# A change to a kernel

A Trainium2 kernel in Tile. Each change is traced through the code before it is run; then its result is given, and at the end why.

## The inputs

From the reference program:

~~~python
kernel_name = 'mk_adaln_d1_jaxref_r4_a8c630'
_drawn_inputs = setup_inputs
def setup_inputs(seed: int=0):
    np.random.seed(seed)
    _w = jnp.asarray
    def _L0_attn_setup():
        import jax, jax.numpy as jnp
        import numpy as np
        B, S, DIM = (2, 512, 256)
        H, DH = (16, 64)
        WIN = 128
        key = jax.random.key(seed)
        k1, k2, k3 = jax.random.split(key, 3)
        x = jax.random.normal(k1, (B, S, DIM), dtype=jnp.float32)
        Wqkv = jax.random.normal(k2, (DIM, 3 * H * DH), dtype=jnp.float32) * DIM ** (-0.5)
        Wout = jax.random.normal(k3, (H * DH, DIM), dtype=jnp.float32) * (H * DH) ** (-0.5)
        return {'x': x, 'Wqkv': Wqkv, 'Wout': Wout}
    _L0_attn_in = _L0_attn_setup()
    def _L0_ffn_setup():
        import math
        import jax, jax.numpy as jnp
        import numpy as np
        B, L, D, FF, E, K = (4, 512, 256, 1024, 8, 2)
        CAPACITY_FACTOR = 1.25
        T = B * L
        CAP = math.ceil(CAPACITY_FACTOR * T * K / E)
        key = jax.random.key(seed)
        ks = jax.random.split(key, 7)
        return {'h': jax.random.normal(ks[0], (B, L, D), dtype=jnp.float32), 'gate_w': 0.02 * jax.random.normal(ks[1], (E, D), dtype=jnp.float32), 'gate_b': jnp.zeros((E,), dtype=jnp.float32), 'W1': 0.02 * jax.random.normal(ks[2], (E, D, FF), dtype=jnp.float32), 'b1': jnp.zeros((E, FF), dtype=jnp.float32), 'W2': 0.02 * jax.random.normal(ks[3], (E, FF, D), dtype=jnp.float32), 'b2': jnp.zeros((E, D), dtype=jnp.float32)}
    _L0_ffn_in = _L0_ffn_setup()
    _L0_c = _w((lambda *s: np.random.randn(*s).astype(np.float32) * 0.05)(2, 256))
    _L0_wmod = _w((lambda *s: np.random.randn(*s).astype(np.float32) * 0.05)(256, 6 * 256) * 256 ** (-0.5))
    _d = {'L0_attn_x': _L0_attn_in['x'], 'L0_attn_Wqkv': _L0_attn_in['Wqkv'], 'L0_attn_Wout': _L0_attn_in['Wout'], 'L0_ffn_gate_w': _L0_ffn_in['gate_w'], 'L0_ffn_gate_b': _L0_ffn_in['gate_b'], 'L0_ffn_W1': _L0_ffn_in['W1'], 'L0_ffn_b1': _L0_ffn_in['b1'], 'L0_ffn_W2': _L0_ffn_in['W2'], 'L0_ffn_b2': _L0_ffn_in['b2'], 'L0_c': _L0_c, 'L0_wmod': _L0_wmod}
    _x0 = _d['L0_attn_x']
    _d['L0_attn_x'] = jax.random.normal(jax.random.fold_in(jax.random.key(seed), 1), (2, 2048, 256), dtype=_x0.dtype)
    del _x0
    return _d
def setup_inputs(seed=0):
    import zlib
    import numpy as np
    out = dict(_drawn_inputs(seed))
    spreads = {'L0_ffn_gate_b': (0.0, 0.8), 'L0_ffn_b1': (0.0, 0.8), 'L0_ffn_b2': (0.0, 0.8)}
    factors = {'L0_ffn_gate_w': 5.811, 'L0_ffn_W1': 7.522, 'L0_ffn_W2': 6.024}
    for name, (base, spread) in spreads.items():
        noise = np.random.default_rng([zlib.crc32(name.encode()), seed]).standard_normal(out[name].shape)
        drawn = base * np.exp(spread * noise) if base else spread * noise
        out[name] = jnp.asarray(drawn.astype(out[name].dtype))
    for name, factor in factors.items():
        out[name] = (out[name] * factor).astype(out[name].dtype)
    return out
~~~

## The kernel

This version passes the check below. Parts that the changes do not touch are left out, as marked.

~~~python
from contextlib import ExitStack
import concourse.bass as bass
import concourse.tile as tile
from concourse import mybir
from concourse._compat import with_exitstack
from concourse.masks import make_identity
FP = mybir.dt.float32
FR = mybir.dt.float32r
I32 = mybir.dt.int32
AF = mybir.ActivationFunctionType
ALU = mybir.AluOpType
AX = mybir.AxisListType
PSUM = bass.MemoryType.PSUM
DRAM = bass.MemoryType.DRAM
P = 128
EPS = 1e-5
MASKED = -1e30
LOG_TINY = -87.33654
BIG = 3.0e38
@with_exitstack
def adaln_block_kernel(
    ctx: ExitStack,
# ... lines 23 to 35 left out
):
    nc = tc.nc
    B, S, D = x.shape
    DH = 64
    H = wqkv.shape[1] // 3 // DH
    HD = H * DH
    E, _, FF = w1.shape
    CAP = 640
    KC = 2
    BUF = KC * CAP
    NSLOT = E * BUF
    T = B * S
    NT = T // P
    ND = D // P
    NP = H // 2
    NF = FF // P
    NB = BUF // P
    SBT = 2
    NG = NT // SBT
    GPB = S // P // SBT
    TS = SBT * P
    EARLY = 4 * P
    WIDE = 6
    QSCALE = DH ** -0.5
    ROW = D + 2 + B * E
    TOK = D
    WGT = D + 2
    xf = x.rearrange("b s d -> (b s) d")
    of = out.rearrange("b s d -> (b s) d")
    dram = ctx.enter_context(tc.tile_pool(name="dram", bufs=1, space=DRAM))
    xbuf = dram.tile([NSLOT, ROW], FP, name="xbuf", tag="xbuf")
    const = ctx.enter_context(tc.tile_pool(name="const", bufs=1))
    bigw = ctx.enter_context(tc.tile_pool(name="bigw", bufs=1))
    stage = ctx.enter_context(tc.tile_pool(name="stage", bufs=2))
    ring = {}
    def bank(name, shape=(P, 512)):
        return ring["pool"].tile(list(shape), FP, tag="ring", name=name, bufs=ring["bufs"])
    ident = const.tile([P, P], FP, name="ident")
    gbr = const.tile([P, B, D], FP, name="gbr")
    rowd = dram.tile([B, 4, D], FP, name="rowd", tag="rowd")
    b1T = const.tile([P, E * NF], FP, name="b1T")
    tri = const.tile([P, P], FP, name="tri")
    ones = const.tile([P, P], FP, name="ones")
    gwT = const.tile([P, ND, E], FP, name="gwT")
    gbias = const.tile([P, E], FP, name="gbias")
    rev = const.tile([P, E], FP, name="rev")
    pref = const.tile([P, NT + 1, KC, E], FP, name="pref")
    tokid = const.tile([P, NT], I32, name="tokid")
    shift = const.tile([P, 1], FP, name="shift")
    fill = const.tile([P, E], I32, name="fill")
    eps = const.tile([P, SBT], FP, name="eps")
    mhalf = const.tile([P, SBT], FP, name="mhalf")
    xp = ctx.enter_context(tc.tile_pool(name="xp", bufs=3))
    cl = ctx.enter_context(tc.tile_pool(name="close", bufs=2))
    small = ctx.enter_context(tc.tile_pool(name="small", bufs=3))
    rows = {}
    def load_rows(b):
        rows["at"] = cl.tile([P, 3, D], FP, tag="rows", name=f"rows_{b}", bufs=1)
        nc.sync.dma_start(
            out=rows["at"].rearrange("p i d -> p (i d)"),
            in_=rowd[b : b + 1, 0:3, :].rearrange("a i d -> a (i d)").to_broadcast([P, 3 * D]),
        )
    def split(hi, lo, raw, scale=None, eng=nc.vector, keep=False):
        if scale is None:
            parts = [nc.scalar.copy(hi, raw), eng.tensor_tensor(lo, raw, hi, ALU.subtract)]
            for p in parts if keep else ():
                tc.keep_in_program_order(p)
        else:
            nc.scalar.mul(hi, raw, scale)
            nc.vector.scalar_tensor_tensor(lo, raw, scale, hi, ALU.mult, ALU.subtract)
    def load_split(hi, lo, src, shape, name, scale=None, pool=stage, eng=nc.vector, keep=False):
        raw = pool.tile(shape, FP, tag="raw", name=f"raw_{name}", bufs=2)
        nc.sync.dma_start(out=raw, in_=src)
        split(hi, lo, raw, scale, eng, keep)
    def load_expert(e, pool, tag):
        w = pool.tile([P, 2, ND * FF + NF * D], FR, tag=tag, name=f"we_{e}", bufs=1)
        wa = w[:, :, 0 : ND * FF].rearrange("p a (k f) -> p a k f", k=ND)
        wb = w[:, :, ND * FF :].rearrange("p a (k d) -> p a k d", k=NF)
        def pieces():
            for i in range(2):
                s = slice(i * FF // 2, (i + 1) * FF // 2)
                load_split(
                    wa[:, 0, :, s], wa[:, 1, :, s], w1[e, :, s].rearrange("(k p) f -> p k f", p=P),
                    [P, ND, FF // 2], f"w1_{e}_{i}", keep=e > 0, eng=nc.gpsimd if e == 1 else nc.vector,
                )
                yield
            for i in range(2):
                s = slice(i * NF // 2, (i + 1) * NF // 2)
                load_split(
                    wb[:, 0, s, :], wb[:, 1, s, :],
                    w2[e, i * FF // 2 : (i + 1) * FF // 2, :].rearrange("(k p) d -> p k d", p=P),
                    [P, NF // 2, D], f"w2_{e}_{i}", keep=e > 0,
                )
                yield
        return wa, wb, pieces()
    attn = ExitStack()
    aw = attn.enter_context(tc.tile_pool(name="attn_w", bufs=1))
    wq = bigw.tile([P, 2, ND, 3 * HD], FR, tag="big", name="wq")
    wo = aw.tile([P, 2, NP, D], FR, name="wo")
    after = aw.tile([P, P], FP, name="after")
    within = aw.tile([P, P], I32, name="within")
    kr = aw.tile([P, 2, NP, 2 * SBT, P], FR, name="kr")
    cols = aw.tile([P, 2, ND, B], FP, name="cols")
    def load_x(g):
        xg = xp.tile([P, SBT, D], FP, tag="x", name=f"x_{g}")
        nc.sync.dma_start(
            out=xg, in_=xf[g * TS : (g + 1) * TS, :].rearrange("(t p) d -> p t d", p=P)
        )
        return xg
    wk = attn.enter_context(tc.tile_pool(name="work", bufs=2, reuse_waits="tile"))
    psa = attn.enter_context(tc.tile_pool(name="psa", bufs=2, space=PSUM, reuse_waits="tile"))
    ring.update(pool=psa, bufs=6)
    def norm_stats(src, name):
        mv = small.tile([P, SBT, 2], FP, tag="mv", name=f"mv_{name}")
        for t in range(SBT):
            st = small.tile([P, 6], FP, tag="st", name=f"st_{name}_{t}")
            nc.vector.bn_stats(st, src[:, t, :])
            nc.vector.bn_aggr(mv[:, t, :], st)
        ve = small.tile([P, SBT], FP, tag="ve", name=f"ve_{name}")
        nc.gpsimd.tensor_tensor(ve, mv[:, :, 1], eps, ALU.add)
        rs = small.tile([P, SBT], FP, tag="rs", name=f"rs_{name}")
        nc.gpsimd.tensor_tensor(rs, ve, mhalf, ALU.pow)
        return mv, rs
    def passes(out_, pairs, start=True, stop=True, **kw):
        last = len(pairs) - 1
        for n, ((ah, al), (bh, bl)) in enumerate(pairs):
            for i, (a, b) in enumerate(((ah, bh), (ah, bl), (al, bh))):
                nc.tensor.matmul(
                    out=out_, lhsT=a, rhs=b,
                    start=start and n == 0 and i == 0,
                    stop=stop and n == last and i == 2, **kw,
                )
    qs, vs, xs, hs = {}, {}, {}, {}
    def norm(g):
        b = g // GPB
        xg = xs[g]
        mv, rs = norm_stats(xg, f"a{g}")
        yield
        z = wk.tile([P, SBT, D], FP, tag="t2", name=f"z_{g}")
        for t in range(SBT):
            nc.vector.tensor_scalar(
                z[:, t, :], xg[:, t, :], mv[:, t, 0:1], rs[:, t : t + 1],
                ALU.subtract, ALU.mult,
            )
        yield
        tp = bank(f"tp_h{g}")
        for k in range(ND):
            for t in range(SBT):
                nc.tensor.transpose(
                    tp[:, k * TS + t * P : k * TS + (t + 1) * P], z[:, t, k * P : (k + 1) * P], ident
                )
        hT = wk.tile([P, ND, TS], FP, tag="t2", name=f"hT_{g}")
        for k in range(ND):
            nc.vector.tensor_scalar(
                hT[:, k, :], tp[:, k * TS : (k + 1) * TS],
                cols[:, 1, k, b : b + 1], cols[:, 0, k, b : b + 1], ALU.mult, ALU.add,
            )
        yield
        hh = wk.tile([P, ND, TS], FR, tag="hh", name=f"hh_{g}")
        hl = wk.tile([P, ND, TS], FR, tag="hl", name=f"hl_{g}")
        nc.scalar.copy(hh, hT)
        yield
        nc.vector.tensor_tensor(hl, hT, hh, ALU.subtract)
        hs[g] = (hh, hl)
        yield
    def project_qk(g, p2, i):
        hh, hl = hs[g]
        slot = (g % 2) * SBT
        pq = bank(f"pq_{g}_{p2}_{i}")
        for j in range(2):
            f = slice(i * HD + (2 * p2 + j) * P, i * HD + (2 * p2 + j + 1) * P)
            passes(
                pq[:, j * TS : (j + 1) * TS],
                [
                    ((wq[:, 0, k, f], wq[:, 1, k, f]), (hh[:, k, :], hl[:, k, :]))
                    for k in range(ND)
                ],
            )
        if i == 0:
            qh = wk.tile([P, 2, TS], FR, tag="qh", name=f"qh_{g}_{p2}")
            ql = wk.tile([P, 2, TS], FR, tag="ql", name=f"ql_{g}_{p2}")
            qs[g, p2] = (qh, ql)
            src, dh, dl = pq.rearrange("p (j t) -> p j t", j=2), qh, ql
        else:
            src = pq.rearrange("p (j t n) -> p j t n", j=2, t=SBT)
            dh, dl = (kr[:, n, 2 * p2 : 2 * p2 + 2, slot : slot + SBT, :] for n in range(2))
        return dh, dl, src
    def part(dh, dl, src):
        nc.scalar.copy(dh, src)
        nc.vector.tensor_tensor(dl, src, dh, ALU.subtract)
    def project_v(g, t, hf):
        hh, hl = hs[g]
        pv = bank(f"pv_{g}_{t}_{hf}")
        f = slice(2 * HD + hf * 512, 2 * HD + (hf + 1) * 512)
        passes(
            pv,
            [
                (
                    (hh[:, k, t * P : (t + 1) * P], hl[:, k, t * P : (t + 1) * P]),
                    (wq[:, 0, k, f], wq[:, 1, k, f]),
                )
                for k in range(ND)
            ],
        )
        v = wl.tile([P, 512], FP, tag=f"v{t}{hf}", name=f"v_{g}_{t}_{hf}", bufs=1 + t)
        nc.scalar.copy(v, pv)
        vs[g, t, hf] = v
    first = norm(0)
    with tc.tile_pool(name="setup", bufs=1) as sp:
        cr = sp.tile([B * ND, P], FP, name="cr")
        nc.sync.dma_start(out=cr, in_=c.rearrange("b (k p) -> (b k) p", p=P))
        xs[0] = load_x(0)
        wm = sp.tile([P, ND, 6 * D], FP, name="wm")
        wmv = wmod.rearrange("(k p) f -> p k f", p=P)
        nc.sync.dma_start(out=wm[:, :, 0 : 2 * D], in_=wmv[:, :, 0 : 2 * D])
        gw = sp.tile([E, D], FP, name="gw")
        nc.scalar.dma_start(out=gw, in_=gate_w)
        b1r = sp.tile([E * NF, P], FP, name="b1r")
# ... lines 254 to 263 left out
        zero = sp.tile([P, P], FP, name="zero")
# ... lines 265 to 269 left out
        wf = sp.tile([P, P], FP, name="wf")
# ... lines 271 to 275 left out
        irev = sp.tile([P, E], I32, name="irev")
# ... lines 277 to 283 left out
        sg = sp.tile([B * ND, P], FP, name="sg")
        nc.scalar.activation(sg, cr, AF.Exp, scale=-1.0)
# ... lines 286 to 290 left out
        scT = sp.tile([P, B, ND], FP, name="scT")
# ... lines 292 to 309 left out
        for _ in first:
# ... lines 311 to 339 left out
        wide4 = sp.tile([B, 4, D], FP, name="wide4")
        sgn = sp.tile([B, D], FP, name="sgn")
        mag = sp.tile([B, D], FP, name="mag")
# ... lines 343 to 368 left out
        blank = stage.tile([P, ROW], FP, tag="raw", name="blank")
        nc.gpsimd.memset(blank, 0.0)
        nc.gpsimd.memset(blank[:, TOK : TOK + 1].bitcast(I32), 2 * T)
    def clear(i):
        for r0 in range(i * BUF, (i + 1) * BUF, CAP):
            tc.keep_in_program_order(
                nc.scalar.dma_start(
                    out=xbuf[r0 : r0 + CAP, :].rearrange("(p n) d -> p n d", p=P),
                    in_=blank.rearrange("p (a d) -> p a d", a=1).to_broadcast([P, CAP // P, ROW]),
                )
            )
    wl = attn.enter_context(tc.tile_pool(name="work_late", bufs=2, reuse_waits="tile"))
    early = attn.enter_context(tc.tile_pool(name="early", bufs=1, reuse_waits="tile"))
    def key_blocks(g, t):
        own = (g % 2) * SBT + t
        before = (own - 1) % (2 * SBT)
        if before < own:
            return slice(before, own + 1), 0
        return slice(own, before + 1, before - own), 1
    scs, pms, mxs, dens, pTs, avs = {}, {}, {}, {}, {}, {}
    def scores(g, hp):
        first = g % GPB == 0
# ... lines 391 to 408 left out
    def pack(g, hp):
        sc = scs.pop((g, hp))
        pm = wk.tile([P, 2, SBT, P], FP, tag="pm", name=f"pm_{g}_{hp}", bufs=4)
        first = g % GPB == 0
# ... lines 413 to 429 left out
    def maximum(g, hp):
        mx = small.tile([P, 2, SBT], FP, tag="mx", name=f"mx_{g}_{hp}")
        nc.vector.tensor_reduce(
            mx.rearrange("p h t -> p (h t)"), pms[g, hp].rearrange("p h t k -> p (h t) k"), AX.X,
            ALU.max, negate=True,
        )
        mxs[g, hp] = mx
    def exps(g, hp, tiles):
        pm, mx = pms[g, hp], mxs[g, hp]
        if (g, hp) not in dens:
            dens[g, hp] = small.tile([P, 2, SBT], FP, tag="den", name=f"den_{g}_{hp}", bufs=4)
        den = dens[g, hp]
        for i in tiles:
            h, t = divmod(i, SBT)
            nc.scalar.activation(
                pm[:, h, t, :], pm[:, h, t, :], AF.Exp, bias=mx[:, h, t : t + 1],
                accum_out=den[:, h, t : t + 1],
            )
    def normalize(g, hp):
        pm, den = pms[g, hp], dens.pop((g, hp))
        rd = small.tile([P, 2, SBT], FP, tag="rd", name=f"rd_{g}_{hp}")
        nc.vector.reciprocal(rd, den)
        pmv = pm.rearrange("p h t k -> p (h t) k")
        nc.gpsimd.tensor_tensor(
            pmv, pmv,
            rd.rearrange("p h (t a) -> p (h t) a", a=1).to_broadcast([P, 2 * SBT, P]),
            ALU.mult,
        )
    tps = {}
    def turn(g, hp):
        pm = pms.pop((g, hp))
        tp = bank(f"tp_{g}_{hp}", (P, 2, SBT, P))
        for h in range(2):
            for t in range(SBT):
                nc.tensor.transpose(tp[:, h, t, :], pm[:, h, t, :], ident)
        tps[g, hp] = tp
    def unpack(g, hp):
        t0 = 1 if g % GPB == 0 else 0
        n = SBT - t0
        pT = wl.tile([P, 2, SBT, 2, P], FP, tag="pT", name=f"pT_{g}_{hp}")
# ... lines 470 to 480 left out
    def values(g, hp):
        pT = pTs.pop((g, hp))
        nm = f"{g}_{hp}"
        av = bank(f"av_{nm}", (P, TS))
        hf = hp // (NP // 2)
        f0 = (hp % (NP // 2)) * P
        parts = [(vs[g, 0, hf], P, 3 * P, 0), (vs[g, 1, hf], 3 * P, 4 * P, P)]
        if g % GPB:
            parts.append((vs[g - 1, 1, hf], 0, P, 0))
        for n, (v, lo, hi, q0) in enumerate(parts):
            for h in range(2):
                nc.tensor.matmul(
                    out=av[h * DH : (h + 1) * DH, q0 : q0 + hi - lo],
                    lhsT=v[:, f0 + h * DH : f0 + (h + 1) * DH],
                    rhs=pT[:, h, lo:hi],
                    start=(n == 0), stop=(n == len(parts) - 1), skip_group_check=True,
                )
        ah = wl.tile([P, TS], FR, tag="ah", name=f"ah_{nm}")
        al = wl.tile([P, TS], FR, tag="al", name=f"al_{nm}")
        avs[g, hp] = (ah, al)
        part(ah, al, av)
    pos = {}
    placed = []
    def out_project(g, hp):
        ah, al = avs.pop((g, hp))
        if hp == 0:
            pos[g] = psa.tile([P, SBT, D], FP, tag="po", name=f"po_{g}")
        for t in range(SBT):
            s = slice(t * P, (t + 1) * P)
            passes(
                pos[g][:, t, :],
                [((ah[:, s], al[:, s]), (wo[:, 0, hp, :], wo[:, 1, hp, :]))],
                start=(hp == 0 and t == 0), stop=(hp == NP - 1), skip_group_check=True,
            )
    def close(g):
        b = g // GPB
        j0 = g * SBT
        late = g >= NG - 2
        adder = nc.vector if late else nc.gpsimd
        po, xg = pos.pop(g), xs.pop(g)
        def wide2(a):
            return a.rearrange("p (t d) -> p t d", t=1).to_broadcast([P, SBT, D])
        h2 = cl.tile([P, SBT, ROW], FP, tag="h2", name=f"h2_{g}")
        hd = h2[:, :, 0:D]
        nc.vector.tensor_tensor(hd, po, wide2(rows["at"][:, 0, :]), ALU.mult)
# ... lines 526 to 537 left out
        adder.tensor_tensor(hd, hd, wide2(rows["at"][:, 2, :]), ALU.mult)
        adder.tensor_tensor(hd, hd, wide2(rows["at"][:, 1, :]), ALU.add)
# ... lines 540 to 552 left out
        h2T = cl.tile([P, SBT * ND, P], FP, tag="h2T", name=f"h2T_{g}", bufs=1)
# ... lines 554 to 562 left out
        lg = small.tile([P, SBT, E], FP, tag="lg", name=f"lg_{g}")
# ... lines 564 to 567 left out
        def tile3(name):
            return small.tile([P, SBT, E], FP, tag=name, name=f"{name}_{g}", bufs=2)
        def tile2(name, n=SBT):
            return small.tile([P, n], FP, tag=name, name=f"{name}_{g}", bufs=2)
        def wide(a):
            return a.rearrange("p (t a) -> p t a", a=1).to_broadcast([P, SBT, E])
# ... lines 574 to 582 left out
        oh = small.tile([P, SBT, KC, E], FP, tag="oh", name=f"oh_{g}")
        pick = small.tile([P, SBT, KC], FP, tag="pick", name=f"pick_{g}")
# ... lines 585 to 590 left out
            first = tile2("first")
# ... lines 592 to 607 left out
        def totals(j, o):
            nc.tensor.matmul(
                out=cnt[:, o : o + KC * E], lhsT=ones,
                rhs=pref[:, j, :, :].rearrange("p k e -> p (k e)"), start=True, stop=True,
            )
            both = small.tile([P, KC, E], FP, tag="both", name=f"both_{g}_{o}", bufs=2)
            nc.vector.tensor_scalar(
                both.rearrange("p k e -> p (k e)"), cnt[:, o : o + KC * E], float(CAP), None, ALU.min
            )
            total = small.tile([P, E], FP, tag="total", name=f"total_{g}_{o}", bufs=2)
            nc.vector.tensor_tensor(total, both[:, 0, :], both[:, 1, :], ALU.add)
            return total
        if g == NG - 2:
            total = totals(j0, n)
            nc.vector.tensor_scalar(shift, total[:, 0:1], -1.0, float(EARLY), ALU.mult, ALU.add)
            nc.vector.tensor_scalar(shift, shift, 0.0, None, ALU.max)
        nc.tensor.matmul(out=cnt[:, 0:n], lhsT=tri, rhs=ohf, start=True, stop=False)
        nc.tensor.matmul(
            out=cnt[:, 0:n], lhsT=ones,
# ... lines 627 to 638 left out
        pk = pick.rearrange("p t k -> p (t k)")
        def own(counts, name):
            mine = small.tile([P, SBT, KC, E], FP, tag="mine", name=f"{name}_mine_{g}", bufs=2)
            nc.vector.tensor_tensor(mine, counts, oh, ALU.mult)
            r = tile2(name, SBT * KC)
            nc.vector.tensor_reduce(r, mine.rearrange("p t k e -> p (t k) e"), AX.X, ALU.add)
            return r
        kept = small.tile([P, SBT, KC, E], FP, tag="kept", name=f"kept_{g}", bufs=2)
# ... lines 647 to 649 left out
        both = tile3("all")
        nc.vector.tensor_tensor(both, kept[:, :, 0, :], kept[:, :, 1, :], ALU.add)
        pos_ = own(
            both.rearrange("p t (a e) -> p t a e", a=1).to_broadcast([P, SBT, KC, E]), "pos"
        )
        rank = own(cnt[:, 0:n].rearrange("p (t k e) -> p t k e", t=SBT, k=KC), "rank")
        yield
        over = tile2("over", SBT * KC)
        nc.vector.tensor_scalar(over, rank, float(CAP), float(2 * NSLOT), ALU.is_ge, ALU.mult)
        rows_of = NSLOT
        if late:
            rows_of = NSLOT - EARLY
            sel = tile2("sel", SBT * KC)
            nc.vector.tensor_scalar(
                sel, pk, float(E * P), shift[:, 0:1], ALU.is_equal, ALU.mult
            )
            nc.vector.tensor_tensor(pos_, pos_, sel, ALU.add)
        slot = tile2("slot", SBT * KC)
        nc.vector.scalar_tensor_tensor(slot, pk, float(NB), pos_, ALU.mult, ALU.subtract)
        sslot = small.tile([P, SBT * KC], I32, tag="sslot", name=f"sslot_{g}")
        nc.vector.scalar_tensor_tensor(sslot, over, -1.0, slot, ALU.add, ALU.add)
        for t in range(SBT):
            for k in range(KC):
# ... lines 673 to 682 left out
                for other in placed:
                    tc.declare_no_dep(put, other, reason="different rows")
                placed.append(put)
        if g == NG - 1:
            total = totals(NT, n)
            nc.vector.tensor_tensor(total[:, 0:1], total[:, 0:1], shift, ALU.add)
            nc.vector.tensor_copy(fill, total)
    LAG = 2
    items = []
    for e in range(E):
        head = 2 if e == 0 else 4 if e == E - 1 else WIDE
        ends = [0, *range(head, NB + 1, 2)]
        items += [(e, range(lo, hi)) for lo, hi in zip(ends, ends[1:])]
    NI = len(items)
    xts, xTs, hms, yps, b2s = {}, {}, {}, {}, {}
    def narrow(q):
        return q > NI - NB // 2 + 1
    def load_b2(e):
        pool = mp if e else const
        b2s[e] = pool.tile([P, D], FP, tag="b2", name=f"b2_{e}")
        nc.sync.dma_start(out=b2s[e], in_=b2[e : e + 1, :].to_broadcast([P, D]))
    def load_slots(q, more=0):
        e, tiles = items[q]
        hi = items[q + more][1].stop
        m = hi - tiles.start
        if q < 2:
            xt = (cl if q else early).tile([P, m, ROW], FP, tag="xt", name=f"xt_{q}", bufs=1)
        else:
            w = WIDE if m > 4 or not more else 4
            xt = mp.tile([P, w, ROW], FP, tag=f"xt{w}", name=f"xt_{q}", bufs=1 if w == 4 else 2)
        r0 = (E - e) * BUF - hi * P
        nc.sync.dma_start(
            out=xt[:, 0:m, :], in_=xbuf[r0 : r0 + m * P, :].rearrange("(n p) d -> p n d", p=P)
        )
        for i in range(q, q + more + 1):
            t = items[i][1]
            xts[i] = xt[:, hi - t.stop : hi - t.start, :]
    def turn_slots(q, n0):
        tiles = items[q][1]
        if n0 == 0:
            w = len(tiles)
            if q and (w > 2 or items[q - 1][0] == E - 1 and items[q - 1][1].start == 0):
                w = WIDE
            xTs[q] = [
                (mp if q else early).tile([P, ND, w * P], FR, tag=f"xT{i}{w}", name=f"xT{i}_{q}")
                for i in range(2)
            ]
        m = min(2, len(tiles) - n0)
        if m <= 0:
            return
        tp = bank(f"tp_x{q}_{n0}")
        tpv = tp.rearrange("p (d s) -> p d s", d=ND)
        for n in range(m):
            for d in range(ND):
                turned = nc.tensor.transpose(
                    tpv[:, d, n * P : (n + 1) * P], xts[q][:, n0 + n, d * P : (d + 1) * P], ident
                )
                if q > 5:
                    tc.keep_in_program_order(turned)
        s = slice(n0 * P, (n0 + m) * P)
        split(xTs[q][0][:, :, s], xTs[q][1][:, :, s], tpv[:, :, 0 : m * P])
    def first_layer(q, f):
        e, tiles = items[q]
        wa = experts[e][0]
        xh, xl = xTs[q]
        bias = b1T[:, e * NF + f : e * NF + f + 1]
        W = len(tiles) * P
        pool, w, bufs = (mp, WIDE * P, 1) if q else (early, W, 1)
        per = w // W
        if f % per == 0:
            first_layer.at = [
                pool.tile([P, w], FR, tag=f"hm{i}", name=f"hm{i}_{q}_{f}", bufs=2 + bufs)
                for i in range(2)
            ]
        o = (f % per) * W
        hh, hl = (a[:, o : o + W] for a in first_layer.at)
        r = pool.tile([P, w], FP, tag="r", name=f"r_{q}_{f}", bufs=1)
        nw = (W + 511) // 512
        for i in range(nw):
            s = slice(i * W // nw, (i + 1) * W // nw)
            if q:
                ph = pm_.tile([P, 512], FP, tag="ph", name=f"ph_{q}_{f}_{i}", bufs=3)
            else:
                ph = bank(f"ph_{q}_{f}_{i}")
            phv = ph[:, 0 : W // nw]
            passes(
                phv,
                [
                    (
                        (wa[:, 0, d, f * P : (f + 1) * P], wa[:, 1, d, f * P : (f + 1) * P]),
                        (xh[:, d, s], xl[:, d, s]),
                    )
                    for d in range(ND)
                ],
            )
            nc.scalar.activation(hh[:, s], phv, AF.Relu, bias=bias)
            nc.vector.tensor_scalar(r[:, s], phv, bias, 0.0, ALU.add, ALU.max)
        (nc.vector if q else nc.gpsimd).tensor_tensor(hl, r[:, 0:W], hh, ALU.subtract)
        hms[q, f] = (hh, hl)
    def second_layer(q, f, only=None):
        e, tiles = items[q]
        wb = experts[e][1]
        hh, hl = hms[q, f]
        two = 1 if narrow(q) else 2
        if q not in yps:
            if q:
                yps[q] = [
                    pm_.tile([P, 2, D], FP, tag=f"y{i}", name=f"y{i}_{q}")
                    for i in range((len(tiles) + two - 1) // two)
                ]
            else:
                yps[q] = [psa.tile([P, 2, D], FP, tag="po", name="y0")]
        for n in range(len(tiles)):
            if only is not None and n != only:
                continue
            s = slice(n * P, (n + 1) * P)
            passes(
                yps[q][n // two][:, n % two, :],
                [((hh[:, s], hl[:, s]), (wb[:, 0, f, :], wb[:, 1, f, :]))],
                start=(f == 0 and n % two == 0), stop=(f == NF - 1), skip_group_check=True,
            )
    scales = {}
    def scale_of(q, n):
        o = WGT + items[q][0]
        pool = mp if q else early
        gw_ = pool.tile([P, D], FP, tag="gw", name=f"gw_{q}_{n}", bufs=6 if q else 1)
        wt = [xts[q][:, n, o + b * E : o + b * E + 1] for b in range(B)]
        tc.keep_in_program_order(nc.scalar.mul(gw_, gbr[:, 0, :], wt[0]))
        nc.vector.scalar_tensor_tensor(gw_, gbr[:, 1, :], wt[1], gw_, ALU.mult, ALU.add)
        tok = pool.tile([P, 1], I32, tag="tok", name=f"tok_{q}_{n}", bufs=7 if q else 1)
        nc.gpsimd.tensor_copy(tok, xts[q][:, n, TOK : TOK + 1].bitcast(I32))
        return gw_, tok
    given = {}
    ready = []
    def results(q, n0, m):
        e = items[q][0]
        two = 1 if narrow(q) else 2
        if q:
            ys = mp.tile([P, 2, D], FP, tag="ys", name=f"ys_{q}_{n0}", bufs=4)
        else:
            ys = early.tile([P, 2, D], FP, tag="ys", name=f"ys_{q}_{n0}")
        nc.vector.tensor_tensor(
            ys[:, 0:m, :], yps[q][n0 // two][:, 0:m, :],
            b2s[e].rearrange("p (a d) -> p a d", a=1).to_broadcast([P, m, D]), ALU.add,
        )
        ready.extend((q, n0 + i, ys[:, i, :]) for i in range(m))
    def give():
        for q, n, y in ready:
            gw_, tok = scales.pop((q, n)) if q else scale_of(q, n)
            (nc.vector if items[q][0] == E - 1 else nc.gpsimd).tensor_tensor(y, y, gw_, ALU.mult)
            add = nc.gpsimd.indirect_dma_start(
                out=of,
                out_offset=bass.IndirectOffsetOnAxis(
                    ap=tok[:, 0:1], axis=0
                ),
                in_=y,
                in_offset=None,
                bounds_check=T - 1,
                oob_is_err=False,
                compute_op=ALU.add,
            )
            ins = add.ins
            for other in given.get(q, ()):
                tc.declare_no_dep(ins, other, reason="different rows")
            given.setdefault(q, []).append(ins)
        ready.clear()
    NU = NG * NP
    NW = NU // 2
    VALUES = [(0, 0), (1, 0), (0, 1), (1, 1)]
    NORM = ["0B", "1A", "1H", "2A", "2B"]
    CLOSE = ["0H", "1A", "1B", "2H", "3H", "4A", "4B", "5H", "6A", "6C"]
    LATE = {
        NG - 3: ["0H", "1A", "1B", "2H", "3H", "4A", "4B", "4H", "4C", "4C"],
        NG - 2: ["0H", "1A", "1B", "2H", "2H", "2C", "2C", "3H", "3C", "3C"],
        NG - 1: ["0H"],
    }
    places = {}
    def place(work, w, at):
        for a in at:
            places.setdefault((w + int(a[0]), a[1]), []).append(work)
    for g in range(NG):
        if g:
            place(norm(g), (g - 1) * (NP // 2), NORM)
        last = close(g)
        place(last, g * (NP // 2) + 6, LATE.get(g, CLOSE))
    def go(w, at):
        for work in places.pop((w, at), ()):
            if w < NW:
                next(work, None)
            else:
                with tc.high_priority():
                    next(work, None)
    def first_item():
        turn_slots(0, 0)
        yield
        for f in range(NF + LAG):
            if f < NF:
                first_layer(0, f)
            if f >= LAG:
                second_layer(0, f - LAG)
            yield
        results(0, 0, 2)
    def pair(w):
        return [divmod(u, NP) for u in (2 * w, 2 * w + 1)] if 0 <= w < NW else [None, None]
    def iteration(w):
        g, p2 = divmod(w, NP // 2)
        if p2 == NP // 2 - 1 and g + 2 < NG:
            xs[g + 2] = load_x(g + 2)
        for i in range(2 * w - 2, 2 * w):
            if 0 <= i < E:
                clear(i)
        new, old, turned, done = pair(w), pair(w - 1), pair(w - 2), pair(w - 3)
        g1, p1 = divmod(w + 1, NP // 2)
        if turned[0]:
            turn(*turned[0])
            unpack(*turned[0])
        if old[0]:
            normalize(*old[0])
        go(w, "A")
        if w + 1 < NW:
            q = project_qk(g1, p1, 0)
        if old[1]:
            exps(*old[1], [0])
        if w + 1 < NW:
            part(*q)
        if turned[1]:
            turn(*turned[1])
        if old[1]:
            exps(*old[1], [1, 2])
        if turned[1]:
            unpack(*turned[1])
        if old[1]:
            exps(*old[1], [3])
        go(w, "B")
        if w + 1 < NW:
            k = project_qk(g1, p1, 1)
        if old[1]:
            normalize(*old[1])
        if w + 1 < NW:
            part(*k)
        if done[0]:
            out_project(*done[0])
        if w < NW:
            project_v(g, *VALUES[p2])
        if done[1]:
            out_project(*done[1])
        go(w, "H")
        go(w, "C")
        for u in new:
            if u:
                scores(*u)
        if new[0]:
            pack(*new[0])
            maximum(*new[0])
            pack(*new[1])
        if turned[0]:
            values(*turned[0])
        if new[0]:
            maximum(*new[1])
            exps(*new[0], [0, 1])
        if turned[1]:
            values(*turned[1])
        if new[0]:
            exps(*new[0], [2, 3])
    STEPS = {NW: 3, NW + 1: 4, NW + 2: 4}
    start = first_item()
    experts = {}
    part(*project_qk(0, 0, 1))
    everything = {mybir.EngineType.PE, mybir.EngineType.Activation, mybir.EngineType.DVE, mybir.EngineType.Pool}
    with tc.manual_schedule(engines=everything):
        for w in range(NW):
            iteration(w)
            if w == NW - 2:
                load_b2(0)
                load_slots(0)
    experts[0] = load_expert(0, bigw, "big")
    for _ in experts[0][2]:
        pass
    for w in range(NW, NW + 3):
        iteration(w)
        if w == NW + 2:
            load_slots(1)
        for _ in range(STEPS[w]):
            next(start, None)
    for _ in start:
        with tc.high_priority():
            next(last, None)
    for _ in last:
        pass
    give()
    attn.close()
    mp = ctx.enter_context(tc.tile_pool(name="moe", bufs=2, reuse_waits="tile"))
    pm_ = ctx.enter_context(tc.tile_pool(name="pmoe", bufs=1, space=PSUM, reuse_waits="tile"))
    ring.update(pool=pm_, bufs=2)
    experts[1] = load_expert(1, mp, "odd")
    load_b2(1)
    turn_slots(1, 0)
    def item(q, steps):
        m = len(items[q][1])
        for f in range(NF + (0 if narrow(q) else LAG)):
            if f < NF:
                first_layer(q, f)
            for step in steps.get(f, ()):
                step()
            if f >= LAG and not narrow(q):
                second_layer(q, f - LAG)
            n = f - 1 if q > 1 else f - 5
            if 0 <= n < m:
                scales[q, n] = scale_of(q, n)
        if narrow(q):
            for n in range(m):
                for f in range(NF):
                    second_layer(q, f, n)
                results(q, n, 1)
                give()
        else:
            for n0 in range(0, m, 2):
                results(q, n0, min(2, m - n0))
            give()
    def do(f, *a):
        return lambda: f(*a)
    def start_expert(e):
        if e < E and e not in experts:
            experts[e] = load_expert(e, *((bigw, "big") if e % 2 == 0 else (mp, "odd")))
            load_b2(e)
    def piece(e):
        start_expert(e)
        if e < E:
            next(experts[e][2], None)
    def fills():
        _, v = nc.values_load_multi_w_load_instructions(
            fill[0:1, 0:E], min_val=0, max_val=BUF
        )
        filled.extend(v)
    def further(q):
        e, tiles = items[q]
        with tc.If(filled[e] > tiles.start * P):
            more = q + 1 < NI and items[q + 1][0] == e
            item(q, {3: [do(turn_slots, q + 1, 0)]} if more else {})
            if more:
                further(q + 1)
    filled = []
    item(
        1,
        {
            **{f: [do(piece, 1)] for f in range(2)},
            2: [do(load_slots, 2, 2)],
            4: [do(load_slots, 5)],
            7: [do(turn_slots, 2, 0)],
        },
    )
    item(
        2,
        {
            0: [do(piece, 1)],
            1: [do(piece, 1)],
            7: [do(turn_slots, 3, 0)],
            4: [do(turn_slots, 5, 0)],
            5: [do(turn_slots, 5, 2), fills],
            6: [do(turn_slots, 5, 4)],
        },
    )
    further(3)
    heads = [q for q in range(5, NI) if items[q][1].start == 0]
    for q, q2 in zip(heads, heads[1:] + [NI]):
        e = items[q][0]
        more = {f: [do(piece, e + 1)] for f in (0, 2, 4, 6)}
        more[0].append(do(load_slots, q + 1, q2 - q - 2))
        more[7] = [do(turn_slots, q + 1, 0)]
        if q2 < NI:
# ... lines 1053 to 1057 left out
_INS = [
# ... lines 1059 to 1061 left out
def kernel(**inputs):
# ... lines 1063 to 1067 left out
    for name in _INS:
        a = _np.ascontiguousarray(inputs[name])
        arrays[f"in_{name}_dram"] = a
        args.append(
            nc.dram_tensor(f"in_{name}_dram", a.shape, mybir.dt.from_np(a.dtype), kind="ExternalInput").ap()
        )
    shape = arrays["in_L0_attn_x_dram"].shape
    args.append(nc.dram_tensor("out_0_dram", shape, FP, kind="ExternalOutput").ap())
# ... lines 1076 to 1080 left out
~~~

## The check

Each version is built for the chip and then run in the instruction-level simulator with its race detector on. The run must end, and the outputs must be finite and agree with the reference within bounds. A version can fail by a data race, a semaphore race, a deadlock, NaN or inf, wrong values, a read of memory that it has not written, or a refusal by the build. The simulator fills memory that was never written with NaN and refuses most reads of bytes that still belong to an earlier tile. Tile gives a tile its slot at its first write; tiles of one tag take their slots in the order in which the code first writes them, while other ready work may be reordered; a deadlock over slots is found when the kernel is built.

## Change 1, to the kernel above

~~~diff
--- before.py
+++ after.py
@@ -81,7 +81,7 @@
     rev = const.tile([P, E], FP, name="rev")
     pref = const.tile([P, NT + 1, KC, E], FP, name="pref")
     tokid = const.tile([P, NT], I32, name="tokid")
-    shift = const.tile([P, 1], FP, name="shift")
+    shift = const.tile([P, 2], FP, name="shift")
     fill = const.tile([P, E], I32, name="fill")
     eps = const.tile([P, SBT], FP, name="eps")
     mhalf = const.tile([P, SBT], FP, name="mhalf")
@@ -103,38 +103,61 @@
         else:
             nc.scalar.mul(hi, raw, scale)
             nc.vector.scalar_tensor_tensor(lo, raw, scale, hi, ALU.mult, ALU.subtract)
-    def load_split(hi, lo, src, shape, name, scale=None, pool=stage, eng=nc.vector, keep=False):
+    def load(src, shape, name, pool=stage):
         raw = pool.tile(shape, FP, tag="raw", name=f"raw_{name}", bufs=2)
         nc.sync.dma_start(out=raw, in_=src)
-        split(hi, lo, raw, scale, eng, keep)
-    def load_expert(e, pool, tag):
-        w = pool.tile([P, 2, ND * FF + NF * D], FR, tag=tag, name=f"we_{e}", bufs=1)
-        wa = w[:, :, 0 : ND * FF].rearrange("p a (k f) -> p a k f", k=ND)
-        wb = w[:, :, ND * FF :].rearrange("p a (k d) -> p a k d", k=NF)
-        def pieces():
-            for i in range(2):
+        return raw
+    def load_split(hi, lo, src, shape, name, scale=None, pool=stage, eng=nc.vector):
+        split(hi, lo, load(src, shape, name, pool), scale, eng)
+    class Expert:
+        def __init__(self, e):
+            self.e, self.w, self.raws, self.pieces = e, None, {}, self.steps()
+        def parts(self):
+            if self.w is None:
+                tag = ("big", "odd")[self.e % 2]
+                self.w = bigw.tile(
+                    [P, 2, ND * FF + NF * D], FR, tag=tag, name=f"we_{self.e}", bufs=1
+                )
+            return (
+                self.w[:, :, 0 : ND * FF].rearrange("p a (k f) -> p a k f", k=ND),
+                self.w[:, :, ND * FF :].rearrange("p a (k d) -> p a k d", k=NF),
+            )
+        def get(self, i):
+            e, s = self.e, slice(i % 2 * FF // 2, (i % 2 + 1) * FF // 2)
+            if i < 2:
+                src, shape = w1[e, :, s].rearrange("(k p) f -> p k f", p=P), [P, ND, FF // 2]
+            else:
+                src, shape = w2[e, s, :].rearrange("(k p) d -> p k d", p=P), [P, NF // 2, D]
+            self.raws[i] = load(src, shape, f"w_{e}_{i}")
+        def use(self, i):
+            wa, wb = self.parts()
+            if i < 2:
                 s = slice(i * FF // 2, (i + 1) * FF // 2)
-                load_split(
-                    wa[:, 0, :, s], wa[:, 1, :, s], w1[e, :, s].rearrange("(k p) f -> p k f", p=P),
-                    [P, ND, FF // 2], f"w1_{e}_{i}", keep=e > 0, eng=nc.gpsimd if e == 1 else nc.vector,
-                )
+                hi, lo = wa[:, 0, :, s], wa[:, 1, :, s]
+            else:
+                s = slice((i - 2) * NF // 2, (i - 1) * NF // 2)
+                hi, lo = wb[:, 0, s, :], wb[:, 1, s, :]
+            split(hi, lo, self.raws.pop(i), keep=self.e > 1)
+        def steps(self):
+            ahead = 2 if self.e < 2 else 0
+            for i in range(ahead):
+                self.get(i)
+            if ahead:
                 yield
-            for i in range(2):
-                s = slice(i * NF // 2, (i + 1) * NF // 2)
-                load_split(
-                    wb[:, 0, s, :], wb[:, 1, s, :],
-                    w2[e, i * FF // 2 : (i + 1) * FF // 2, :].rearrange("(k p) d -> p k d", p=P),
-                    [P, NF // 2, D], f"w2_{e}_{i}", keep=e > 0,
-                )
+            for i in range(4):
+                if not ahead:
+                    self.get(i)
+                self.use(i)
+                if ahead and i + ahead < 4:
+                    self.get(i + ahead)
                 yield
-        return wa, wb, pieces()
     attn = ExitStack()
     aw = attn.enter_context(tc.tile_pool(name="attn_w", bufs=1))
     wq = bigw.tile([P, 2, ND, 3 * HD], FR, tag="big", name="wq")
     wo = aw.tile([P, 2, NP, D], FR, name="wo")
     after = aw.tile([P, P], FP, name="after")
     within = aw.tile([P, P], I32, name="within")
-    kr = aw.tile([P, 2, NP, 2 * SBT, P], FR, name="kr")
+    kr = bigw.tile([P, 2, NP, 2 * SBT, P], FR, tag="odd", name="kr")
     cols = aw.tile([P, 2, ND, B], FP, name="cols")
     def load_x(g):
         xg = xp.tile([P, SBT, D], FP, tag="x", name=f"x_{g}")
@@ -617,10 +640,13 @@
             total = small.tile([P, E], FP, tag="total", name=f"total_{g}_{o}", bufs=2)
             nc.vector.tensor_tensor(total, both[:, 0, :], both[:, 1, :], ALU.add)
             return total
-        if g == NG - 2:
+        if late:
+            e = g - (NG - 2)
             total = totals(j0, n)
-            nc.vector.tensor_scalar(shift, total[:, 0:1], -1.0, float(EARLY), ALU.mult, ALU.add)
-            nc.vector.tensor_scalar(shift, shift, 0.0, None, ALU.max)
+            nc.vector.tensor_scalar(
+                shift[:, e : e + 1], total[:, e : e + 1], -1.0, float(EARLY), ALU.mult, ALU.add
+            )
+            nc.vector.tensor_scalar(shift[:, e : e + 1], shift[:, e : e + 1], 0.0, None, ALU.max)
         nc.tensor.matmul(out=cnt[:, 0:n], lhsT=tri, rhs=ohf, start=True, stop=False)
         nc.tensor.matmul(
             out=cnt[:, 0:n], lhsT=ones,
@@ -659,11 +685,12 @@
         rows_of = NSLOT
         if late:
             rows_of = NSLOT - EARLY
-            sel = tile2("sel", SBT * KC)
-            nc.vector.tensor_scalar(
-                sel, pk, float(E * P), shift[:, 0:1], ALU.is_equal, ALU.mult
-            )
-            nc.vector.tensor_tensor(pos_, pos_, sel, ALU.add)
+            for e in range(g - (NG - 2) + 1):
+                sel = tile2("sel", SBT * KC)
+                nc.vector.tensor_scalar(
+                    sel, pk, float((E - e) * P), shift[:, e : e + 1], ALU.is_equal, ALU.mult
+                )
+                nc.vector.tensor_tensor(pos_, pos_, sel, ALU.add)
         slot = tile2("slot", SBT * KC)
         nc.vector.scalar_tensor_tensor(slot, pk, float(NB), pos_, ALU.mult, ALU.subtract)
         sslot = small.tile([P, SBT * KC], I32, tag="sslot", name=f"sslot_{g}")
@@ -685,12 +712,12 @@
                 placed.append(put)
         if g == NG - 1:
             total = totals(NT, n)
-            nc.vector.tensor_tensor(total[:, 0:1], total[:, 0:1], shift, ALU.add)
+            nc.vector.tensor_tensor(total[:, 0:2], total[:, 0:2], shift, ALU.add)
             nc.vector.tensor_copy(fill, total)
     LAG = 2
     items = []
     for e in range(E):
-        head = 2 if e == 0 else 4 if e == E - 1 else WIDE
+        head = 2 if e == 0 else 4 if e in (1, E - 1) else WIDE
         ends = [0, *range(head, NB + 1, 2)]
         items += [(e, range(lo, hi)) for lo, hi in zip(ends, ends[1:])]
     NI = len(items)
@@ -721,7 +748,7 @@
         tiles = items[q][1]
         if n0 == 0:
             w = len(tiles)
-            if q and (w > 2 or items[q - 1][0] == E - 1 and items[q - 1][1].start == 0):
+            if q and (w > 2 or items[q - 1][0] in (1, E - 1) and items[q - 1][1].start == 0):
                 w = WIDE
             xTs[q] = [
                 (mp if q else early).tile([P, ND, w * P], FR, tag=f"xT{i}{w}", name=f"xT{i}_{q}")
@@ -737,13 +764,13 @@
                 turned = nc.tensor.transpose(
                     tpv[:, d, n * P : (n + 1) * P], xts[q][:, n0 + n, d * P : (d + 1) * P], ident
                 )
-                if q > 5:
+                if q > 6:
                     tc.keep_in_program_order(turned)
         s = slice(n0 * P, (n0 + m) * P)
         split(xTs[q][0][:, :, s], xTs[q][1][:, :, s], tpv[:, :, 0 : m * P])
     def first_layer(q, f):
         e, tiles = items[q]
-        wa = experts[e][0]
+        wa = experts[e].parts()[0]
         xh, xl = xTs[q]
         bias = b1T[:, e * NF + f : e * NF + f + 1]
         W = len(tiles) * P
@@ -777,11 +804,11 @@
             )
             nc.scalar.activation(hh[:, s], phv, AF.Relu, bias=bias)
             nc.vector.tensor_scalar(r[:, s], phv, bias, 0.0, ALU.add, ALU.max)
-        (nc.vector if q else nc.gpsimd).tensor_tensor(hl, r[:, 0:W], hh, ALU.subtract)
+        nc.vector.tensor_tensor(hl, r[:, 0:W], hh, ALU.subtract)
         hms[q, f] = (hh, hl)
     def second_layer(q, f, only=None):
         e, tiles = items[q]
-        wb = experts[e][1]
+        wb = experts[e].parts()[1]
         hh, hl = hms[q, f]
         two = 1 if narrow(q) else 2
         if q not in yps:
@@ -848,12 +875,13 @@
         ready.clear()
     NU = NG * NP
     NW = NU // 2
-    VALUES = [(0, 0), (1, 0), (0, 1), (1, 1)]
+    VALUES = [[(0, 0)], [(1, 0)], [(0, 1)], [(1, 1)]]
+    LAST_VALUES = [[(0, 0)], [(1, 0)], [(0, 1), (1, 1)], []]
     NORM = ["0B", "1A", "1H", "2A", "2B"]
     CLOSE = ["0H", "1A", "1B", "2H", "3H", "4A", "4B", "5H", "6A", "6C"]
     LATE = {
-        NG - 3: ["0H", "1A", "1B", "2H", "3H", "4A", "4B", "4H", "4C", "4C"],
-        NG - 2: ["0H", "1A", "1B", "2H", "2H", "2C", "2C", "3H", "3C", "3C"],
+        NG - 3: ["0H", "1A", "1B", "2B", "2H", "3A", "3B", "3H", "3C", "3C"],
+        NG - 2: ["0H", "1A", "1B", "2A", "2H", "2C", "3A", "3B", "3M", "3C"],
         NG - 1: ["0H"],
     }
     places = {}
@@ -865,23 +893,32 @@
             place(norm(g), (g - 1) * (NP // 2), NORM)
         last = close(g)
         place(last, g * (NP // 2) + 6, LATE.get(g, CLOSE))
+    def layers(q):
+        for f in range(NF + LAG):
+            if f < NF:
+                first_layer(q, f)
+            if f >= LAG:
+                second_layer(q, f - LAG)
+            if q and 0 <= f - 4 < len(items[q][1]):
+                scales[q, f - 4] = scale_of(q, f - 4)
+            yield
+        for n0 in range(0, len(items[q][1]), 2):
+            results(q, n0, 2)
+    def first_item():
+        load_b2(0)
+        load_slots(0)
+        yield
+        turn_slots(0, 0)
+        yield
+        yield from layers(0)
+    experts = {e: Expert(e) for e in range(2)}
+    first = first_item()
+    place(experts[0].pieces, NW - 4, ["0A", "3A", "3B", "3C", "4A"])
+    place(experts[1].pieces, NW, ["0B", "1A", "1C", "2A", "2C"])
+    place(first, NW - 2, ["0A", *"2M 2H 2C 3A 3B 3M 3C 4A 4B".split()])
     def go(w, at):
         for work in places.pop((w, at), ()):
-            if w < NW:
-                next(work, None)
-            else:
-                with tc.high_priority():
-                    next(work, None)
-    def first_item():
-        turn_slots(0, 0)
-        yield
-        for f in range(NF + LAG):
-            if f < NF:
-                first_layer(0, f)
-            if f >= LAG:
-                second_layer(0, f - LAG)
-            yield
-        results(0, 0, 2)
+            next(work, None)
     def pair(w):
         return [divmod(u, NP) for u in (2 * w, 2 * w + 1)] if 0 <= w < NW else [None, None]
     def iteration(w):
@@ -923,7 +960,9 @@
         if done[0]:
             out_project(*done[0])
         if w < NW:
-            project_v(g, *VALUES[p2])
+            for a in VALUES[p2] if g + 1 < NG else LAST_VALUES[p2]:
+                project_v(g, *a)
+        go(w, "M")
         if done[1]:
             out_project(*done[1])
         go(w, "H")
@@ -944,39 +983,42 @@
             values(*turned[1])
         if new[0]:
             exps(*new[0], [2, 3])
-    STEPS = {NW: 3, NW + 1: 4, NW + 2: 4}
-    start = first_item()
-    experts = {}
     part(*project_qk(0, 0, 1))
     everything = {mybir.EngineType.PE, mybir.EngineType.Activation, mybir.EngineType.DVE, mybir.EngineType.Pool}
-    with tc.manual_schedule(engines=everything):
-        for w in range(NW):
-            iteration(w)
-            if w == NW - 2:
-                load_b2(0)
-                load_slots(0)
-    experts[0] = load_expert(0, bigw, "big")
-    for _ in experts[0][2]:
-        pass
-    for w in range(NW, NW + 3):
+    order = tc.manual_schedule(engines=everything)
+    order.__enter__()
+    for w in range(NW + 3):
         iteration(w)
-        if w == NW + 2:
-            load_slots(1)
-        for _ in range(STEPS[w]):
-            next(start, None)
-    for _ in start:
-        with tc.high_priority():
-            next(last, None)
-    for _ in last:
-        pass
+    next(last)
+    next(first)
+    next(last)
+    next(first)
+    next(first, None)
     give()
     attn.close()
     mp = ctx.enter_context(tc.tile_pool(name="moe", bufs=2, reuse_waits="tile"))
     pm_ = ctx.enter_context(tc.tile_pool(name="pmoe", bufs=1, space=PSUM, reuse_waits="tile"))
     ring.update(pool=pm_, bufs=2)
-    experts[1] = load_expert(1, mp, "odd")
+    load_slots(1)
+    load_slots(5)
     load_b2(1)
     turn_slots(1, 0)
+    second = layers(1)
+    for f in range(NF + LAG + 1):
+        next(last, None)
+        next(second, None)
+        if f in (6, 8):
+            turn_slots(5, f - 6)
+    load_slots(2, 2)
+    load_slots(6, 2)
+    third = layers(5)
+    for f in range(NF + LAG + 1):
+        next(third, None)
+        if f == 0:
+            give()
+        if f in (4, 6):
+            turn_slots(f - 2 if f == 4 else 6, 0)
+    order.__exit__(None, None, None)
     def item(q, steps):
         m = len(items[q][1])
         for f in range(NF + (0 if narrow(q) else LAG)):
@@ -1003,12 +1045,12 @@
         return lambda: f(*a)
     def start_expert(e):
         if e < E and e not in experts:
-            experts[e] = load_expert(e, *((bigw, "big") if e % 2 == 0 else (mp, "odd")))
+            experts[e] = Expert(e)
             load_b2(e)
     def piece(e):
         start_expert(e)
         if e < E:
-            next(experts[e][2], None)
+            next(experts[e].pieces, None)
     def fills():
         _, v = nc.values_load_multi_w_load_instructions(
             fill[0:1, 0:E], min_val=0, max_val=BUF
@@ -1022,28 +1064,16 @@
             if more:
                 further(q + 1)
     filled = []
-    item(
-        1,
-        {
-            **{f: [do(piece, 1)] for f in range(2)},
-            2: [do(load_slots, 2, 2)],
-            4: [do(load_slots, 5)],
-            7: [do(turn_slots, 2, 0)],
-        },
-    )
-    item(
-        2,
-        {
-            0: [do(piece, 1)],
-            1: [do(piece, 1)],
-            7: [do(turn_slots, 3, 0)],
-            4: [do(turn_slots, 5, 0)],
-            5: [do(turn_slots, 5, 2), fills],
-            6: [do(turn_slots, 5, 4)],
-        },
-    )
+    item(2, {0: [give], 3: [fills], 5: [do(turn_slots, 3, 0)]})
     further(3)
-    heads = [q for q in range(5, NI) if items[q][1].start == 0]
+    more = {f: [do(piece, 2)] for f in (0, 2, 4, 6)}
+    more[1] = [do(load_slots, 9)]
+    more[7] = [do(turn_slots, 7, 0)]
+    for i in range(3):
+        more.setdefault(4 + i, []).append(do(turn_slots, 9, 2 * i))
+    item(6, more)
+    further(7)
+    heads = [q for q in range(9, NI) if items[q][1].start == 0]
     for q, q2 in zip(heads, heads[1:] + [NI]):
         e = items[q][0]
         more = {f: [do(piece, e + 1)] for f in (0, 2, 4, 6)}
~~~

### Trace

1. The diff in order.
 - `shift` grows to `[P, 2]`.
 - `load_expert` becomes class `Expert`, with `get` (DMA into tag `raw`, 2 bufs) and `use` (split). Both weight tags, `big` and `odd`, now sit in `bigw`.
 - `kr` moves to `bigw` tag `odd`.
 - `close`: the shift is computed for expert 0 at g = NG-2 and for expert 1 at g = NG-1, and `sel` is applied per expert. `total[:, 0:2]` gains `shift`.
 - `items`: expert 1 gets head 4. `turn_slots` width rule and the `q > 6` threshold change.
 - `hl` is always on vector.
 - Placement: `LAST_VALUES`, new `LATE`, place "M", and generators `layers` and `first_item`.
 - `manual_schedule` on PE, Activation, DVE and Pool now runs through items 0, 1 and 5.
 - The tail has new `load_slots`/`turn_slots` calls, and `item(2)`, `item(6)` and `heads` from 9.

2. Sizes. B·S = 4096, so NT = 32, NG = 16, NP = 8, NW = 64, NB = 10. Expert 0 has items 0..4 (2 tiles each). Expert 1 has items 5 = range(0,4), 6 = (4,6), 7 = (6,8), 8 = (8,10). Expert 2 starts at item 9, matching `range(9, NI)`.

3. Does expert 0 overwrite `wq` too soon? `use(0)` is at w = 63 "A". The last `project_qk` is at w = 62. `LAST_VALUES[2]` puts the last `project_v` at w = 62, and `LAST_VALUES[3]` is empty. All `wq` reads precede the new tile.

4. `kr` and `we_1` share `odd`: 2·8·4·128·4 = 32 KiB against 2·4096·4 = 32 KiB. The last `scores` is at w = 63; `use(0)` of expert 1 is at w = 65 "A". No conflict. For `raw`, expert 0's `use(3)` at w = 64 "A" precedes expert 1's two gets at w = 64 "B", and each later get follows a use. Two slots suffice.

5. The value tiles. `v_15_0_1` (1 buf) is now written at w = 62, as before. `v_15_1_1` moves from w = 63 to 62 and reuses the slot of `v_13_1_1`, last read by `values(14, 7)` at w = 61. That closes it.

6. `first_item`: 10 placed nexts plus 3 after the loop make 13, for 2 + 10 yields and the `results` tail. Its load is at w = 62 "A"; `close(13)` has its tenth next at w = 61 "C". `turn_slots(0, 0)` is at w = 64 "M" and the layer starts at 64 "H", after the last `use` of expert 0 at 64 "A". `y0` is first written at w = 65 and takes the slot of `po_14`, read in `close(14)`'s first segment at w = 62 "H".

7. Early rows of expert 1. At g = 15 `totals(j0, n)` counts groups 0..14, and `shift[:, 1:2]` pushes group 15's rows to position 512 or beyond. `load_slots(5)` reads positions 0..511 after group 14's puts, placed up to w = 65 "C". `fill` adds both shifts. The values are consistent. `cnt` columns n.. get two `start=True` matmuls, the second after group `[0:n]` is complete; per the Trainium skill's PSUM page `first_mm` clears bits and not data, so the rank columns survive.

8. `attn.close()` now comes after three segments of `close(15)`. Its later `bank` calls would use `pm_`. The segment boundaries lie partly in left-out lines, so which segment allocates `cnt` cannot be checked here. The 11 further nexts leave room for 10 segments in all.

9. Next, the tag `xt6` in the new tail. `w = WIDE if m > 4 or not more else 4`, with `bufs=1 if w == 4 else 2`.
 - `load_slots(5)`: more = 0, so w = 6: tag `xt6`, slot 0.
 - `load_slots(2, 2)`: m = 10 - 4 = 6: tag `xt6`, slot 1.
 - `load_slots(6, 2)`: m = 10 - 4 = 6: tag `xt6`, the third tile over two slots.
 `load_slots(1)` has q < 2 and uses `cl`, so it takes none of these. `xt_6` thus needs `xt_5` or `xt_2` to be released.

10. When is `xt_2` released? It covers items 2, 3 and 4, used in `item(2, ...)` and `further(3)`, all after the third loop. So `xt_6` must take the slot of `xt_5`.

11. When is `xt_5` released? Its transposes run in the second loop at f = 6 and 8. The third loop runs `layers(5)`, whose line `if q and 0 <= f - 4 < len(items[q][1])` calls `scale_of(5, f - 4)` at f = 4, 5, 6, 7. `scale_of` reads `xts[q][:, n, o + b * E : ...]` as a scalar on Activation and on DVE, and copies TOK on Pool. The last reads of `xt_5` are `scale_of(5, 3)`, at f = 7.

12. Which instruction needs `xt_6` first? `if f in (4, 6): turn_slots(f - 2 if f == 4 else 6, 0)`. At f = 4 this is item 2. At f = 6 it is `turn_slots(6, 0)`, after step 6 of `third` (with `scale_of(5, 2)`) and before step 7. It writes PE transposes from `xts[6]`, then `split` writes `nc.scalar.copy` and a DVE subtract from that bank.

13. Can these be passed by the later reads? The loop lies before `order.__exit__`, so PE, Activation, DVE and Pool are under the manual order. On Activation the queue reads: `split` copy for item 6, then step 7's Relu, then `nc.scalar.mul(gw_, gbr[:, 0, :], wt[0])` of `scale_of(5, 3)`. The PSUM page states that ScalarE and VectorE queues are strict FIFO, so the mul cannot start before the copy.

14. The cycle: the `split` copy waits for the PE transposes of item 6; those wait for the DMA into `xt_6`; that DMA waits for the release of `xt_5`; the release waits for `scale_of(5, 3)`; its mul stands behind the `split` copy on Activation. The sync DMA's freedom does not help, since it has no free slot. In the code before, items following a head loaded through `xt4` (m = 4, more = 1), so this collision did not arise. The loop is unconditional, so no input avoids it.

15. Remaining places: `xT_6` takes the second slot of `xT06` (bufs 2) and does not collide. `gw` needs 2 + 4 of its 6 slots. PSUM in `pm_` stays 2 + 3 + 3 = 8 banks. `yps[5]` begins at f = 2, after `results(1)`.

16. Weighing: the three-tiles-in-two-slots cycle holds on every schedule that respects the manual order, and a slot deadlock is met when the kernel is built, ahead of any numerical effect. The residual doubts are whether the manual order leaves some freedom, and the left-out lines of `close`. The forecast is a deadlock over the `xt6` slots at `turn_slots(6, 0)`.

Verdict before the run: it deadlocks (chance of passing: 7 in 100).

### Result

The version deadlocked.

~~~text
DeadlockException: Deadlock detected!
Tile raw_w_2_2_13510 (needed by I-13511, InstDMACopy from kernel.py::108) is waiting for a slot of tag 'raw' of pool 'stage' (bufs=2); all of that tag's slots are held by raw_w_2_0_13430, raw_w_2_1_13464.
Tile b2_3_13990 (needed by I-13991, InstDMACopy from kernel.py::730) is waiting for a slot of tag 'b2' of pool 'moe' (bufs=2); all of that tag's slots are held by b2_1_12267, b2_2_13428.
Tile xt_6_12558 (needed by I-12559, InstDMACopy from kernel.py::741) is waiting for a slot of tag 'xt6' of pool 'moe' (bufs=2); all of that tag's slots are held by xt_2_12556, xt_5_12265.
Tile xt_13_14772 (needed by I-14773, InstDMACopy from kernel.py::741) is waiting for a slot of tag 'xt4' of pool 'moe' (bufs=1); all of that tag's slots are held by xt_10_13997.
If the tiles on a line above must be live at the same time, raise bufs= for their tag or give some of them another tag.
  line 1106, in kernel: with tile.TileContext(nc, schedule_with_timeline_sim=True) as tc:
~~~

## Trying a fix

Steps 9 to 14 found this fault. The message confirms it: `xt_6_12558` waits for tag `xt6` of `moe` (bufs=2), held by `xt_2_12556` and `xt_5_12265`. The repair can queue item 6's transposes behind `scale_of(5, 3)` at f = 7; moving that call needs no third slot.

~~~diff
--- before.py
+++ after.py
@@ -1017,5 +1017,5 @@
         if f == 0:
             give()
-        if f in (4, 6):
+        if f in (4, 8):
             turn_slots(f - 2 if f == 4 else 6, 0)
     order.__exit__(None, None, None)
~~~

At f = 8 every read of `xt_5` is already queued ahead of item 6's transposes, so its slot can be freed and the load of `xt_6` can run. `turn_slots(6, 0)` still comes before `item(6, more)`. No tile or space is added, and `xt_9` can later take the slot of `xt_2`. The `raw`, `b2` and `xt4` waits appear to follow from the first stall. A race or wrong value that the deadlock hid, perhaps in the left-out parts of `close`, remains the main risk. Chance of passing: 73 in 100.

The patched version passed the check.

The run confirms that placing item 6's transposes after `scale_of(5, 3)` breaks the cycle, and that the raw, b2 and `xt4` waits needed no repair of their own. It tells nothing about step 8's question of where `cnt` is allocated; the patched version was not run on a chip. The patch cures the fault. It gives up issuing item 6's transposes before steps 7 and 8 of `layers(5)`. Issuing `scale_of(5, n)` earlier was another place.

## Why change 1 failed

A slot passes on only after its old tile's last read, so under a fixed engine order no instruction that waits for the new tile, directly or through another engine, may stand ahead of that read in the queue of the read's engine. The rule comes from the code and the message. Before the change, expert 1's remainder had 4 tiles and loaded through `xt4`, and its items ran outside `manual_schedule`.

On a chip. The build stops while the instructions are being ordered, so no program exists and nothing reaches a chip.

The trace in hindsight. The forecast of a deadlock was right. Steps 9 to 13 decide it, with the `xt6` count and the f = 6 against f = 7 order recounting correctly. Step 14 draws the cycle rightly but has loose words: "items following a head loaded through `xt4` (m = 4, more = 1)". That holds for experts 1 to 6; in the earlier kernel items 2 to 4 of expert 0 and the three items after the head of expert 7 load 6 tiles with more = 2 through `xt6`. Step 10 is wrong to put every use of `xt_2` after the third loop: `turn_slots(2, 0)` reads it inside that loop at f = 4, as step 12 says. Its last reads do come after the loop, so `xt_6` still had to take the slot of `xt_5`. Step 8 rested on left-out lines of `close`; the patched version keeps that arrangement and passes. The first result settles step 16's doubt whether the manual order leaves freedom: not enough to break the cycle.

To carry over. When a change fixes engine order by hand and loads one more tile into a tag, count the live tiles against `bufs`, then check that no read of the tile to be evicted, late ones such as `scale_of` included, is queued on its engine behind an instruction that waits, directly or through other engines, for the new one.
